# A change to a kernel

A Trainium2 kernel in raw Bass. Each change is traced through the code before it is run; then its result is given, and at the end why.

## The kernel

This version passes the check below.

~~~python
from contextlib import ExitStack
import numpy as np
import concourse.bass as bass
from concourse import mybir
from concourse.bass import IndirectOffsetOnAxis
P = 128
SAMPLES, C, T = 128, 32, 512
PER_TILE = P // C
TILES = SAMPLES // PER_TILE
CHUNKS = T // P
KINDS0, KINDS1 = 16, 32
EXPERTS, R0, R1 = 3, 32, 8
R = R0 + R1
HALF = T // 2 + 1
SCALING = 16.0 / 32.0
LAYERS = 2
RING = 3
FIRST_MIX = 2
MIDDLE = TILES - 2
def fourier_basis():
    t = np.arange(HALF, dtype=np.float64)
    f = np.empty((T, HALF), np.float64)
    f[0] = 1.0 / np.sqrt(T)
    for k in range(1, (T - 1) // 2 + 1):
        angle = 2.0 * np.pi * ((k * t) % T) / T
        f[2 * k - 1] = np.sqrt(2.0 / T) * np.cos(angle)
        f[2 * k] = np.sqrt(2.0 / T) * np.sin(angle)
        f[2 * k, t * 2 % T == 0] = 0.0
    f[T - 1] = np.where(t % 2 == 0, 1.0, -1.0) / np.sqrt(T)
    return np.ascontiguousarray(f.reshape(P, CHUNKS // 2, 2, HALF).transpose(2, 0, 1, 3).astype(np.float32))
def build(nc, x, kinds_in, mix0, w_base, b_base, enc, coefs, masks,
          mix1, sign_bits, scale, basis, out):
    f32, f32r, u8 = mybir.dt.float32, mybir.dt.float32r, mybir.dt.uint8
    i32, u32 = mybir.dt.int32, mybir.dt.uint32
    ALU, ACT = mybir.AluOpType, mybir.ActivationFunctionType
    bf16 = mybir.dt.bfloat16
    x_tiles = x.rearrange("(n s) c t -> n (s c) t", s=PER_TILE)
    out_tiles = out.rearrange("(n s) c t -> n (s c) t", s=PER_TILE)
    mix_rows = [mix.rearrange("k c d -> (k c) d") for mix in (mix0, mix1)]
    ctx = ExitStack()
    with ctx:
        def sb(name, shape, dt):
            return ctx.enter_context(nc.sbuf_tensor(name, shape, dt))
        def bank(name):
            return ctx.enter_context(nc.psum_tensor(name, [P, T], f32))
        def sem(name):
            return ctx.enter_context(nc.semaphore(name))
        kinds = sb("kinds", [P, TILES, LAYERS], i32)
        channel = sb("channel", [P, 1], i32)
        partition = sb("partition", [P, 1], i32)
        row_of = sb("row_of", [P, TILES, LAYERS], i32)
        row_now = sb("row_now", [P, RING, LAYERS], i32)
        gathered = sb("gathered", [P, RING, LAYERS, C], f32)
        blocks = sb("blocks", [P, RING, LAYERS, P], f32)
        idle = sb("idle", [P, T], bf16)
        w_sb = sb("w_sb", [P, CHUNKS, T], f32)
        basis_sb = sb("basis_sb", [P, 2, CHUNKS // 2, HALF], f32)
        coefs_sb = sb("coefs_sb", [P, EXPERTS, CHUNKS * R], f32)
        masks_sb = sb("masks_sb", [P, EXPERTS, CHUNKS * R], u8)
        masked = sb("masked", [P, EXPERTS, CHUNKS * R], f32)
        pair = sb("pair", [P, CHUNKS * R], f32)
        decode = sb("decode", [P, CHUNKS, P], f32)
        enc_sb = sb("enc_sb", [P, T], f32)
        odd_part = sb("odd_part", [P, HALF], f32)
        mirrored = sb("mirrored", [P, HALF], f32)
        constant2 = sb("constant2", [P, 1], f32)
        spectrum = sb("spectrum", [P, T], f32)
        bits_sb = sb("bits_sb", [P, CHUNKS, T], u8)
        a_high = sb("a_high", [P, CHUNKS, T], f32r)
        a_low = sb("a_low", [P, CHUNKS, T], f32r)
        b_sign = sb("b_sign", [P, CHUNKS, T], f32r)
        ident = sb("ident", [P, P], f32)
        bias = sb("bias", [P, T], f32)
        scale_sb = sb("scale_sb", [P, 1], f32)
        warm = sb("warm", [P, 1], f32)
        x_in = sb("x_in", [P, RING, T], f32)
        x1 = sb("x1", [P, RING, T], f32)
        y0_high = sb("y0_high", [P, T], f32r)
        y0_low = sb("y0_low", [P, T], f32r)
        y1_high = sb("y1_high", [P, T], f32r)
        y1_low = sb("y1_low", [P, T], f32r)
        y0_ps, y1_ps, f0_ps, f1_ps = bank("y0_ps"), bank("y1_ps"), bank("f0_ps"), bank("f1_ps")
        a_ps = [bank(f"a_ps{k}") for k in range(CHUNKS)]
        halves = [slice(half * T // 2, (half + 1) * T // 2) for half in range(2)]
        end_ps = [a_ps[half][:, 0:T // 2] for half in range(2)]
        mirror_sides = [slice(0, HALF), slice(HALF, T)]
        odd_ps, even_ps = y1_ps[:, 0:HALF], f1_ps[:, 0:HALF]
        kinds_loaded, partition_ready, channel_ready, row_of_ready = (
            sem("kinds_loaded"), sem("partition_ready"), sem("channel_ready"), sem("row_of_ready"))
        blocks_zero, idle_zero = sem("blocks_zero"), sem("idle_zero")
        w_loaded = [sem(f"w_loaded{half}") for half in range(2)]
        basis_loaded = [sem(f"basis_loaded{parity}") for parity in range(2)]
        coefs_loaded, masks_loaded = sem("coefs_loaded"), sem("masks_loaded")
        enc_loaded, bits_loaded, bias_loaded, scale_loaded = (
            sem("enc_loaded"), sem("bits_loaded"), sem("bias_loaded"), sem("scale_loaded"))
        ident_zero, ident_ready = sem("ident_zero"), sem("ident_ready")
        masked_ready, pair_ready, decode_ready = sem("masked_ready"), sem("pair_ready"), sem("decode_ready")
        enc_zero, decode_zero = sem("enc_zero"), sem("decode_zero")
        odd_done, even_done, odd_ready = sem("odd_done"), sem("even_done"), sem("odd_ready")
        constant_ready, mirrored_ready, spectrum_ready = sem("constant_ready"), sem("mirrored_ready"), sem("spectrum_ready")
        a_done, a_high_ready, a_low_ready, b_ready = sem("a_done"), sem("a_high_ready"), sem("a_low_ready"), sem("b_ready")
        x_loaded = [sem(f"x_loaded{s}") for s in range(RING)]
        stored = [sem(f"stored{s}") for s in range(RING)]
        rows_gathered = [sem(f"rows_gathered{s}") for s in range(RING)]
        rows_named = sem("rows_named")
        expanded = sem("expanded")
        ended = sem("ended")
        biased = sem("biased")
        mixed0, y0_high_ready, y0_low_ready, fed0, x1_ready = (
            sem("mixed0"), sem("y0_high_ready"), sem("y0_low_ready"), sem("fed0"), sem("x1_ready"))
        mixed1, y1_high_ready, y1_low_ready, fed1, out_ready = (
            sem("mixed1"), sem("y1_high_ready"), sem("y1_low_ready"), sem("fed1"), sem("out_ready"))
        block = ctx.enter_context(nc.Block())
        def load_w(queue, half):
            part = slice(2 * half, 2 * half + 2)
            queue.dma_start(w_sb[:, part, :], w_base.rearrange("(c p) d -> p c d", p=P)[:, part, :]).then_inc(w_loaded[half], 16)
        @block.sync
        def _(sp):
            sp.dma_start(coefs_sb[:, :, :], coefs).then_inc(coefs_loaded, 16)
            sp.dma_start(basis_sb[:, 1], basis[1]).then_inc(basis_loaded[1], 16)
            load_w(sp, 0)
            sp.wait_ge(enc_zero, 1)
            sp.dma_start(enc_sb[0:R, :], enc).then_inc(enc_loaded, 16)
            sp.dma_start(bias[:, :], b_base.partition_broadcast(P)).then_inc(bias_loaded, 16)
            sp.dma_start(x_in[:, 1, :], x_tiles[1]).then_inc(x_loaded[1], 16)
            sp.dma_start(bits_sb[:, :, :], sign_bits.rearrange("(c p) f -> p c f", p=P)).then_inc(bits_loaded, 16)
            sp.dma_start(scale_sb[:, :], scale.partition_broadcast(P)).then_inc(scale_loaded, 16)
            sp.dma_start(x_in[:, 2, :], x_tiles[2]).then_inc(x_loaded[2], 16)
            def load(tile, slot):
                sp.wait_ge(mixed0, tile - RING + 1)
                sp.wait_ge(biased, tile - RING + 1)
                sp.dma_start(x_in[:, slot, :], x_tiles[bass.ds(tile, 1)].rearrange("a p t -> (a p) t")
                             ).then_inc(x_loaded[slot], 16)
            def store(tile, slot):
                sp.wait_ge(out_ready, tile + 1)
                sp.dma_start(out_tiles[bass.ds(tile, 1)].rearrange("a p t -> (a p) t"), x1[:, slot, :]
                             ).then_inc(stored[slot], 16)
            looped = (TILES - RING) // RING * RING
            with sp.Fori(0, looped, RING) as base:
                for u in range(RING):
                    load(base + u + RING, u)
                    store(base + u, u)
            for tile in range(looped, TILES - 1):
                if tile + RING < TILES:
                    load(tile + RING, tile % RING)
                store(tile, tile % RING)
            for half, columns in enumerate(halves):
                sp.wait_ge(out_ready, TILES + half)
                sp.dma_start(out_tiles[TILES - 1][:, columns], x1[:, (TILES - 1) % RING, columns]).then_inc(ended, 16)
            for slot in range(RING):
                sp.wait_ge(stored[slot], 16 * len(range(slot, TILES - 1, RING)))
            sp.wait_ge(ended, 32)
        @block.gpsimd
        def _(pool):
            nc.gpsimd.iota(partition[:, :], pattern=[[0, 1]], base=0, channel_multiplier=1).then_inc(partition_ready, 1)
            nc.gpsimd.memset(ident[:, :], 0.0).then_inc(ident_zero, 1)
            pool.wait_ge(ident_zero, 1)
            nc.gpsimd.affine_select(out=ident[:, :], in_=ident[:, :], compare_op=ALU.not_equal, fill=1.0, base=0,
                                    pattern=[[-1, P]], channel_multiplier=1).then_inc(ident_ready, 1)
            nc.gpsimd.memset(enc_sb[:, :], 0.0).then_inc(enc_zero, 1)
            def gather(rows, slot):
                for layer in range(LAYERS):
                    nc.gpsimd.indirect_dma_start(gathered[:, slot, layer, :], None, mix_rows[layer],
                                                 IndirectOffsetOnAxis(rows[:, layer:layer + 1].bitcast(u32), 0)
                                                 ).then_inc(rows_gathered[slot], 16)
            def add_bias(slot, turn):
                pool.wait_ge(x_loaded[slot], 16 * turn + 16)
                nc.gpsimd.tensor_tensor(out=x1[:, slot, :], in0=x_in[:, slot, :], in1=bias[:, :],
                                        op=ALU.add).then_inc(biased, 1)
            def name_rows(tile, slot):
                nc.gpsimd.tensor_copy(row_now[:, slot, :], row_of[:, bass.ds(tile, 1), :].rearrange("p a l -> p (a l)")
                                      ).then_inc(rows_named, 1)
            def prepare(tile, slot, turn, recycled=True, more=True):
                if more:
                    pool.wait_ge(expanded, PER_TILE * (tile + 1))
                    name_rows(tile + RING, slot)
                    pool.wait_ge(rows_named, tile + 1)
                if recycled:
                    pool.wait_ge(stored[slot], 16 * turn)
                add_bias(slot, turn)
                if more:
                    gather(row_now[:, slot, :], slot)
            pool.wait_ge(row_of_ready, 1)
            gather(row_of[:, 0, :], 0)
            for slot in range(1, RING):
                gather(row_of[:, slot, :], slot)
            pool.wait_ge(bias_loaded, 16)
            for slot in range(RING):
                prepare(slot, slot, 0, recycled=False)
            with pool.Fori(1, TILES // RING - 1) as turn:
                for slot in range(RING):
                    prepare(turn * RING + slot, slot, turn)
            for tile in range((TILES // RING - 1) * RING, TILES):
                prepare(tile, tile % RING, tile // RING, more=(tile + RING < TILES))
        @block.scalar
        def _(act):
            act.dma_start(kinds[:, :, :], kinds_in).then_inc(kinds_loaded, 16)
            act.dma_start(masks_sb[:, :, :], masks).then_inc(masks_loaded, 16)
            act.dma_start(basis_sb[:, 0], basis[0]).then_inc(basis_loaded[0], 16)
            load_w(act, 1)
            act.dma_start(x_in[:, 0, :], x_tiles[0]).then_inc(x_loaded[0], 16)
            act.wait_ge(idle_zero, 1)
            nc.scalar.activation(warm[:, :], idle[:, 0:1], ACT.Copy)
            def expand(slot, turn):
                act.wait_ge(rows_gathered[slot], 16 * LAYERS * (turn + 1))
                for j in range(PER_TILE):
                    part = slice(j * C, (j + 1) * C)
                    nc.scalar.activation(blocks[part, slot, :, part], gathered[part, slot, :, :], ACT.Copy).then_inc(expanded, 1)
            act.wait_ge(odd_done, 1)
            nc.scalar.activation(odd_part[:, :], odd_ps, ACT.Copy, scale=SCALING).then_inc(odd_ready, 1)
            act.wait_ge(blocks_zero, 1)
            expand(0, 0)
            def high0(count):
                act.wait_ge(mixed0, count)
                nc.scalar.activation(y0_high[:, :], y0_ps[:, :], ACT.Copy).then_inc(y0_high_ready, 1)
            def high1(count):
                act.wait_ge(mixed1, count)
                nc.scalar.activation(y1_high[:, :], y1_ps[:, :], ACT.Copy).then_inc(y1_high_ready, 1)
            for k in range(CHUNKS):
                if k == FIRST_MIX:
                    high0(1)
                act.wait_ge(a_done, k + 1)
                nc.scalar.activation(a_high[:, k, :], a_ps[k][:, :], ACT.Copy).then_inc(a_high_ready, 1)
            expand(1, 0)
            expand(2, 0)
            high0(2)
            with act.Fori(0, MIDDLE // RING - 1) as turn:
                for u in range(RING):
                    high1(turn * RING + u + 1)
                    expand(u, turn + 1)
                    high0(turn * RING + u + 3)
            for tile in range(MIDDLE - RING, MIDDLE):
                high1(tile + 1)
                if tile + RING < TILES:
                    expand(tile % RING, tile // RING + 1)
                high0(tile + 3)
            high1(TILES - 1)
            high1(TILES)
        @block.vector
        def _(dve):
            nc.vector.memset(idle[:, :], 0.0).then_inc(idle_zero, 1)
            nc.vector.memset(blocks[:, :, :, :], 0.0).then_inc(blocks_zero, 1)
            nc.vector.memset(decode[:, :, :], 0.0).then_inc(decode_zero, 1)
            dve.wait_ge(partition_ready, 1)
            nc.vector.tensor_scalar(channel[:, :], partition[:, :], C - 1, None, ALU.bitwise_and).then_inc(channel_ready, 1)
            dve.wait_ge(channel_ready, 1)
            dve.wait_ge(kinds_loaded, 16)
            nc.vector.tensor_scalar(row_of[:, :, :], kinds[:, :, :], float(C), channel[:, :], ALU.mult, ALU.add).then_inc(row_of_ready, 1)
            dve.wait_ge(coefs_loaded, 16)
            dve.wait_ge(masks_loaded, 16)
            nc.vector.tensor_tensor(out=masked[:, :, :], in0=coefs_sb[:, :, :], in1=masks_sb[:, :, :], op=ALU.mult).then_inc(masked_ready, 1)
            dve.wait_ge(masked_ready, 1)
            nc.vector.tensor_tensor(out=pair[:, :], in0=masked[:, 0, :], in1=masked[:, 1, :], op=ALU.add).then_inc(pair_ready, 1)
            dve.wait_ge(pair_ready, 1)
            dve.wait_ge(decode_zero, 1)
            for first, rank, at in ((0, R0, 0), (CHUNKS * R0, R1, R0)):
                part = slice(first, first + CHUNKS * rank)
                nc.vector.tensor_tensor(out=decode[:, :, at:at + rank], in0=pair[:, part].rearrange("p (q r) -> p q r", r=rank),
                                        in1=masked[:, 2, part].rearrange("p (q r) -> p q r", r=rank), op=ALU.add).then_inc(decode_ready, 1)
            dve.wait_ge(odd_ready, 1)
            nc.vector.tensor_scalar(constant2[:, :], odd_part[:, 0:1], 2.0, None, ALU.mult).then_inc(constant_ready, 1)
            dve.wait_ge(constant_ready, 1)
            nc.vector.tensor_scalar(mirrored[:, :], odd_part[:, :], -1.0, constant2[:, :], ALU.mult, ALU.add).then_inc(mirrored_ready, 1)
            dve.wait_ge(mirrored_ready, 1)
            dve.wait_ge(even_done, 1)
            nc.vector.scalar_tensor_tensor(out=spectrum[:, 0:HALF], in0=even_ps, scalar=SCALING, in1=odd_part[:, :],
                                           op0=ALU.mult, op1=ALU.add).then_inc(spectrum_ready, 1)
            nc.vector.scalar_tensor_tensor(out=spectrum[:, T - 1:HALF - 1:-1], in0=even_ps[:, 1:HALF - 1], scalar=SCALING,
                                           in1=mirrored[:, 1:HALF - 1], op0=ALU.mult, op1=ALU.add).then_inc(spectrum_ready, 1)
            def low0(count):
                dve.wait_ge(y0_high_ready, count)
                nc.vector.tensor_tensor(out=y0_low[:, :], in0=y0_ps[:, :], in1=y0_high[:, :].bitcast(f32),
                                        op=ALU.subtract).then_inc(y0_low_ready, 1)
            def low1(count):
                dve.wait_ge(y1_high_ready, count)
                nc.vector.tensor_tensor(out=y1_low[:, :], in0=y1_ps[:, :], in1=y1_high[:, :].bitcast(f32),
                                        op=ALU.subtract).then_inc(y1_low_ready, 1)
            def residual0(slot, count):
                dve.wait_ge(biased, count)
                dve.wait_ge(fed0, count)
                nc.vector.tensor_tensor(out=x1[:, slot, :], in0=f0_ps[:, :], in1=x1[:, slot, :],
                                        op=ALU.add).then_inc(x1_ready, 1)
            def residual1(slot, count):
                dve.wait_ge(fed1, count)
                nc.vector.scalar_tensor_tensor(out=x1[:, slot, :], in0=f1_ps[:, :], scalar=scale_sb[:, 0:1],
                                               in1=x1[:, slot, :], op0=ALU.mult, op1=ALU.add).then_inc(out_ready, 1)
            for k in range(CHUNKS):
                if k == FIRST_MIX:
                    low0(1)
                dve.wait_ge(a_high_ready, k + 1)
                nc.vector.tensor_tensor(out=a_low[:, k, :], in0=a_ps[k][:, :], in1=a_high[:, k, :].bitcast(f32),
                                        op=ALU.subtract).then_inc(a_low_ready, 1)
            residual0(0, 1)
            dve.wait_ge(bits_loaded, 16)
            nc.vector.tensor_scalar(b_sign[:, :, :], bits_sb[:, :, :], 2.0, -1.0, ALU.mult, ALU.add).then_inc(b_ready, 1)
            low0(2)
            dve.wait_ge(scale_loaded, 16)
            with dve.Fori(1, 1 + MIDDLE, RING) as base:
                for u in range(RING):
                    low1(base + u)
                    residual0((1 + u) % RING, base + u + 1)
                    low0(base + u + 2)
                    residual1(u, base + u)
            low1(TILES - 1)
            residual0((TILES - 1) % RING, TILES)
            dve.wait_ge(fed1, TILES - 1)
            low1(TILES)
            residual1((TILES - 2) % RING, TILES - 1)
            for half, columns in enumerate(halves):
                dve.wait_ge(fed1, TILES + half)
                nc.vector.scalar_tensor_tensor(out=x1[:, (TILES - 1) % RING, columns], in0=end_ps[half], scalar=scale_sb[:, 0:1],
                                               in1=x1[:, (TILES - 1) % RING, columns], op0=ALU.mult, op1=ALU.add).then_inc(out_ready, 1)
        @block.tensor
        def _(pe):
            pe.wait_ge(idle_zero, 1)
            def warm_up(count):
                for _ in range(count):
                    nc.tensor.matmul(f0_ps[:, :], idle[:, 0:P], idle[:, :], start=True, stop=True)
            def turn_w(half):
                pe.wait_ge(w_loaded[half], 16)
                for k in range(CHUNKS):
                    for c in (2 * half, 2 * half + 1):
                        nc.tensor.matmul(a_ps[k][:, c * P:(c + 1) * P], w_sb[:, c, k * P:(k + 1) * P], ident[:, :],
                                         start=(c == 0), stop=False, is_transpose=True, skip_group_check=True)
            warm_up(18)
            pe.wait_ge(decode_ready, 2)
            for parity, to, done in ((0, odd_ps, odd_done), (1, even_ps, even_done)):
                pe.wait_ge(basis_loaded[parity], 16)
                for n in range(CHUNKS // 2):
                    last = nc.tensor.matmul(to, decode[:, 2 * n + parity, :], basis_sb[:, parity, n, :],
                                            start=(n == 0), stop=(n == CHUNKS // 2 - 1))
                last.then_inc(done, 1)
            def mix(to, of, slot, layer):
                for k in range(CHUNKS):
                    last = nc.tensor.matmul(to[:, k * P:(k + 1) * P], of[:, k * P:(k + 1) * P],
                                            blocks[:, slot, layer, :], start=True, stop=True)
                return last
            def mix0_tile(tile, slot, turn):
                pe.wait_ge(x_loaded[slot], 16 * turn + 16)
                pe.wait_ge(expanded, PER_TILE * (tile + 1))
                mix(y0_ps, x_in[:, slot, :], slot, 0).then_inc(mixed0, 1)
            def mix1_tile(tile, slot):
                pe.wait_ge(x1_ready, tile + 1)
                mix(y1_ps, x1[:, slot, :], slot, 1).then_inc(mixed1, 1)
            def feed0(count, first=False):
                pe.wait_ge(y0_high_ready, count)
                def high(k):
                    if first:
                        pe.wait_ge(a_low_ready, k + 1)
                    for a in (a_high, a_low):
                        last = nc.tensor.matmul(f0_ps[:, :], y0_high[:, k * P:(k + 1) * P], a[:, k, :],
                                                start=(k == 0 and a is a_high), stop=(k == CHUNKS - 1 and a is a_low))
                    return last
                for k in range(CHUNKS - 1):
                    high(k)
                pe.wait_ge(y0_low_ready, count)
                if first:
                    pe.wait_ge(a_high_ready, CHUNKS)
                for k in range(CHUNKS):
                    nc.tensor.matmul(f0_ps[:, :], y0_low[:, k * P:(k + 1) * P], a_high[:, k, :], start=False, stop=False)
                high(CHUNKS - 1).then_inc(fed0, 1)
            def feed1_high(count, to=f1_ps[:, :], columns=slice(0, T)):
                pe.wait_ge(y1_high_ready, count)
                for k in range(CHUNKS):
                    nc.tensor.matmul(to, y1_high[:, k * P:(k + 1) * P], b_sign[:, k, columns], start=(k == 0), stop=False)
            def feed1_low(count, to=f1_ps[:, :], columns=slice(0, T)):
                pe.wait_ge(y1_low_ready, count)
                for k in range(CHUNKS):
                    last = nc.tensor.matmul(to, y1_low[:, k * P:(k + 1) * P], b_sign[:, k, columns],
                                            start=False, stop=(k == CHUNKS - 1))
                last.then_inc(fed1, 1)
            pe.wait_ge(ident_ready, 1)
            turn_w(0)
            turn_w(1)
            pe.wait_ge(enc_loaded, 16)
            for k in range(CHUNKS):
                if k == FIRST_MIX:
                    mix0_tile(0, 0, 0)
                for n, columns in enumerate(mirror_sides if k == 0 else [slice(0, T)]):
                    if k == 0:
                        pe.wait_ge(spectrum_ready, n + 1)
                    last = nc.tensor.matmul(a_ps[k][:, columns], enc_sb[:, k * P:(k + 1) * P], spectrum[:, columns],
                                            start=False, stop=True, skip_group_check=True)
                last.then_inc(a_done, 1)
            feed0(1, first=True)
            mix0_tile(1, 1, 0)
            def step(tile, u, turn, first=False):
                mix1_tile(tile - 1, u % RING)
                feed0(tile + 1)
                mix0_tile(tile + 1, (u + 2) % RING, turn)
                if first:
                    pe.wait_ge(b_ready, 1)
                else:
                    pe.wait_ge(out_ready, tile - 1)
                feed1_high(tile)
                feed1_low(tile)
            for u in range(RING):
                step(1 + u, u, (2 + u) // RING, first=(u == 0))
            with pe.Fori(1, MIDDLE // RING) as turn:
                for u in range(RING):
                    step(turn * RING + 1 + u, u, turn + (2 + u) // RING)
            mix1_tile(TILES - 2, (TILES - 2) % RING)
            feed0(TILES)
            pe.wait_ge(out_ready, TILES - 2)
            feed1_high(TILES - 1)
            mix1_tile(TILES - 1, (TILES - 1) % RING)
            feed1_low(TILES - 1)
            for half in range(2):
                feed1_high(TILES, end_ps[half], halves[half])
            for half in range(2):
                feed1_low(TILES, end_ps[half], halves[half])
INPUTS = ["x", "kinds", "L0_cond_weights", "L0_ffn_W_base", "L0_ffn_b_base", "enc", "coefs", "masks",
          "L1_cond_weights", "L1_ffn_kernel", "L1_ffn_scale"]
def by_partition(per_rank0, per_rank1):
    sides = [np.asarray(a).reshape(EXPERTS, P, -1) for a in (per_rank0, per_rank1)]
    return np.concatenate(sides, axis=2).transpose(1, 0, 2)
def kinds_by_partition(kind0, kind1):
    both = np.stack([np.asarray(k).reshape(TILES, PER_TILE) for k in (kind0, kind1)], axis=2)
    return np.repeat(both.transpose(1, 0, 2), C, axis=0)
def kernel(**inputs):
    import concourse.bacc as bacc
    from concourse.bass_utils import run_bass_kernel_spmd
    nc = bacc.Bacc("TRN2", target_bir_lowering=False, num_devices=1)
    inputs["kinds"] = kinds_by_partition(inputs["itok_B_0_15"], inputs["itok_B_0_30"])
    inputs["enc"] = np.concatenate([inputs["L0_ffn_enc0"], inputs["L0_ffn_enc1"]])
    inputs["coefs"] = by_partition(inputs["L0_ffn_coefs0"], inputs["L0_ffn_coefs1"])
    inputs["masks"] = by_partition(inputs["L0_ffn_mask0"], inputs["L0_ffn_mask1"])
    arrays = {name: np.ascontiguousarray(inputs[name]) for name in INPUTS}
    arrays["fourier_basis"] = fourier_basis()
    args = [nc.dram_tensor(f"in_{name}", a.shape, mybir.dt.from_np(a.dtype), kind="ExternalInput").ap()
            for name, a in arrays.items()]
    out = nc.dram_tensor("out_x", (SAMPLES, C, T), mybir.dt.float32, kind="ExternalOutput").ap()
    build(nc, *args, out)
    result = run_bass_kernel_spmd(nc, [{f"in_{name}": a for name, a in arrays.items()}], core_ids=[0])
    return result.results[0]["out_x"]
~~~

## The check

Each version is built for the chip and then run in the instruction-level simulator with its race detector on. The run must end, and the outputs must be finite and agree with the reference within bounds. A version can fail by a data race, a semaphore race, a deadlock, NaN or inf, wrong values, a read of memory that it has not written, or a refusal by the build. The simulator fills memory that was never written with NaN and refuses most reads of bytes that still belong to an earlier tile.

## Change 1, to the kernel above

~~~diff
--- before.py
+++ after.py
@@ -11,23 +11,24 @@
 KINDS0, KINDS1 = 16, 32
 EXPERTS, R0, R1 = 3, 32, 8
 R = R0 + R1
-HALF = T // 2 + 1
+HALF = T // 2
+QUARTER = T // 4 + 1
+ENC_LOW = P // 2
 SCALING = 16.0 / 32.0
 LAYERS = 2
 RING = 3
 FIRST_MIX = 2
 MIDDLE = TILES - 2
 def fourier_basis():
-    t = np.arange(HALF, dtype=np.float64)
-    f = np.empty((T, HALF), np.float64)
+    t = np.arange(QUARTER, dtype=np.float64)
+    f = np.empty((T, QUARTER), np.float64)
     f[0] = 1.0 / np.sqrt(T)
     for k in range(1, (T - 1) // 2 + 1):
         angle = 2.0 * np.pi * ((k * t) % T) / T
         f[2 * k - 1] = np.sqrt(2.0 / T) * np.cos(angle)
         f[2 * k] = np.sqrt(2.0 / T) * np.sin(angle)
-        f[2 * k, t * 2 % T == 0] = 0.0
     f[T - 1] = np.where(t % 2 == 0, 1.0, -1.0) / np.sqrt(T)
-    return np.ascontiguousarray(f.reshape(P, CHUNKS // 2, 2, HALF).transpose(2, 0, 1, 3).astype(np.float32))
+    return np.ascontiguousarray(f.reshape(P, CHUNKS, QUARTER).astype(np.float32))
 def build(nc, x, kinds_in, mix0, w_base, b_base, enc, coefs, masks,
           mix1, sign_bits, scale, basis, out):
     f32, f32r, u8 = mybir.dt.float32, mybir.dt.float32r, mybir.dt.uint8
@@ -54,17 +55,19 @@
         blocks = sb("blocks", [P, RING, LAYERS, P], f32)
         idle = sb("idle", [P, T], bf16)
         w_sb = sb("w_sb", [P, CHUNKS, T], f32)
-        basis_sb = sb("basis_sb", [P, 2, CHUNKS // 2, HALF], f32)
-        coefs_sb = sb("coefs_sb", [P, EXPERTS, CHUNKS * R], f32)
-        masks_sb = sb("masks_sb", [P, EXPERTS, CHUNKS * R], u8)
-        masked = sb("masked", [P, EXPERTS, CHUNKS * R], f32)
-        pair = sb("pair", [P, CHUNKS * R], f32)
-        decode = sb("decode", [P, CHUNKS, P], f32)
+        basis_sb = sb("basis_sb", [P, CHUNKS, QUARTER], f32)
+        coefs_sb = sb("coefs_sb", [P, EXPERTS, CHUNKS, R], f32)
+        masks_sb = sb("masks_sb", [P, EXPERTS, CHUNKS, R], u8)
+        masked = sb("masked", [P, EXPERTS, CHUNKS, R], f32)
+        pair = sb("pair", [P, CHUNKS, R], f32)
+        decode = sb("decode", [P, CHUNKS + 2, 2, ENC_LOW], f32)
         enc_sb = sb("enc_sb", [P, T], f32)
-        odd_part = sb("odd_part", [P, HALF], f32)
-        mirrored = sb("mirrored", [P, HALF], f32)
+        enc_parts = sb("enc_parts", [P, T], f32r)
         constant2 = sb("constant2", [P, 1], f32)
+        sines = sb("sines", [P, 2, QUARTER], f32)
         spectrum = sb("spectrum", [P, T], f32)
+        spectrum_high = sb("spectrum_high", [P, T], f32r)
+        spectrum_low = sb("spectrum_low", [P, T], f32r)
         bits_sb = sb("bits_sb", [P, CHUNKS, T], u8)
         a_high = sb("a_high", [P, CHUNKS, T], f32r)
         a_low = sb("a_low", [P, CHUNKS, T], f32r)
@@ -83,21 +86,24 @@
         a_ps = [bank(f"a_ps{k}") for k in range(CHUNKS)]
         halves = [slice(half * T // 2, (half + 1) * T // 2) for half in range(2)]
         end_ps = [a_ps[half][:, 0:T // 2] for half in range(2)]
-        mirror_sides = [slice(0, HALF), slice(HALF, T)]
-        odd_ps, even_ps = y1_ps[:, 0:HALF], f1_ps[:, 0:HALF]
+        sine_ps = [sums[:, 0:QUARTER] for sums in (y1_ps, y0_ps)]
+        cosine_ps = [sums[:, 0:QUARTER] for sums in (f1_ps, f0_ps)]
         kinds_loaded, partition_ready, channel_ready, row_of_ready = (
             sem("kinds_loaded"), sem("partition_ready"), sem("channel_ready"), sem("row_of_ready"))
         blocks_zero, idle_zero = sem("blocks_zero"), sem("idle_zero")
         w_loaded = [sem(f"w_loaded{half}") for half in range(2)]
-        basis_loaded = [sem(f"basis_loaded{parity}") for parity in range(2)]
+        basis_loaded = sem("basis_loaded")
         coefs_loaded, masks_loaded = sem("coefs_loaded"), sem("masks_loaded")
         enc_loaded, bits_loaded, bias_loaded, scale_loaded = (
             sem("enc_loaded"), sem("bits_loaded"), sem("bias_loaded"), sem("scale_loaded"))
         ident_zero, ident_ready = sem("ident_zero"), sem("ident_ready")
         masked_ready, pair_ready, decode_ready = sem("masked_ready"), sem("pair_ready"), sem("decode_ready")
         enc_zero, decode_zero = sem("enc_zero"), sem("decode_zero")
-        odd_done, even_done, odd_ready = sem("odd_done"), sem("even_done"), sem("odd_ready")
-        constant_ready, mirrored_ready, spectrum_ready = sem("constant_ready"), sem("mirrored_ready"), sem("spectrum_ready")
+        negated, sines_done, cosines_done, sines_ready = (
+            sem("negated"), sem("sines_done"), sem("cosines_done"), sem("sines_ready"))
+        constant_ready, quarters_ready = sem("constant_ready"), sem("quarters_ready")
+        enc_high_ready, enc_low_ready = sem("enc_high_ready"), sem("enc_low_ready")
+        spectrum_high_ready, spectrum_low_ready = sem("spectrum_high_ready"), sem("spectrum_low_ready")
         a_done, a_high_ready, a_low_ready, b_ready = sem("a_done"), sem("a_high_ready"), sem("a_low_ready"), sem("b_ready")
         x_loaded = [sem(f"x_loaded{s}") for s in range(RING)]
         stored = [sem(f"stored{s}") for s in range(RING)]
@@ -116,11 +122,9 @@
             queue.dma_start(w_sb[:, part, :], w_base.rearrange("(c p) d -> p c d", p=P)[:, part, :]).then_inc(w_loaded[half], 16)
         @block.sync
         def _(sp):
-            sp.dma_start(coefs_sb[:, :, :], coefs).then_inc(coefs_loaded, 16)
-            sp.dma_start(basis_sb[:, 1], basis[1]).then_inc(basis_loaded[1], 16)
+            sp.dma_start(coefs_sb[:, :, :, :], coefs).then_inc(coefs_loaded, 16)
+            sp.dma_start(basis_sb[:, :, :], basis).then_inc(basis_loaded, 16)
             load_w(sp, 0)
-            sp.wait_ge(enc_zero, 1)
-            sp.dma_start(enc_sb[0:R, :], enc).then_inc(enc_loaded, 16)
             sp.dma_start(bias[:, :], b_base.partition_broadcast(P)).then_inc(bias_loaded, 16)
             sp.dma_start(x_in[:, 1, :], x_tiles[1]).then_inc(x_loaded[1], 16)
             sp.dma_start(bits_sb[:, :, :], sign_bits.rearrange("(c p) f -> p c f", p=P)).then_inc(bits_loaded, 16)
@@ -152,12 +156,12 @@
             sp.wait_ge(ended, 32)
         @block.gpsimd
         def _(pool):
+            nc.gpsimd.memset(enc_sb[:, :], 0.0).then_inc(enc_zero, 1)
             nc.gpsimd.iota(partition[:, :], pattern=[[0, 1]], base=0, channel_multiplier=1).then_inc(partition_ready, 1)
             nc.gpsimd.memset(ident[:, :], 0.0).then_inc(ident_zero, 1)
             pool.wait_ge(ident_zero, 1)
             nc.gpsimd.affine_select(out=ident[:, :], in_=ident[:, :], compare_op=ALU.not_equal, fill=1.0, base=0,
                                     pattern=[[-1, P]], channel_multiplier=1).then_inc(ident_ready, 1)
-            nc.gpsimd.memset(enc_sb[:, :], 0.0).then_inc(enc_zero, 1)
             def gather(rows, slot):
                 for layer in range(LAYERS):
                     nc.gpsimd.indirect_dma_start(gathered[:, slot, layer, :], None, mix_rows[layer],
@@ -194,9 +198,11 @@
                 prepare(tile, tile % RING, tile // RING, more=(tile + RING < TILES))
         @block.scalar
         def _(act):
+            act.dma_start(masks_sb[:, :, :, :], masks).then_inc(masks_loaded, 16)
             act.dma_start(kinds[:, :, :], kinds_in).then_inc(kinds_loaded, 16)
-            act.dma_start(masks_sb[:, :, :], masks).then_inc(masks_loaded, 16)
-            act.dma_start(basis_sb[:, 0], basis[0]).then_inc(basis_loaded[0], 16)
+            act.wait_ge(enc_zero, 1)
+            for first in (0, ENC_LOW):
+                act.dma_start(enc_sb[first:first + R, :], enc).then_inc(enc_loaded, 16)
             load_w(act, 1)
             act.dma_start(x_in[:, 0, :], x_tiles[0]).then_inc(x_loaded[0], 16)
             act.wait_ge(idle_zero, 1)
@@ -206,8 +212,17 @@
                 for j in range(PER_TILE):
                     part = slice(j * C, (j + 1) * C)
                     nc.scalar.activation(blocks[part, slot, :, part], gathered[part, slot, :, :], ACT.Copy).then_inc(expanded, 1)
-            act.wait_ge(odd_done, 1)
-            nc.scalar.activation(odd_part[:, :], odd_ps, ACT.Copy, scale=SCALING).then_inc(odd_ready, 1)
+            def spectrum_side(half):
+                act.wait_ge(quarters_ready, 2 * half + 2)
+                nc.scalar.activation(spectrum_high[:, halves[half]], spectrum[:, halves[half]], ACT.Copy, scale=SCALING
+                                     ).then_inc(spectrum_high_ready, 1)
+            for n in range(2):
+                act.wait_ge(sines_done, n + 1)
+                nc.scalar.activation(sines[:, n, :], sine_ps[n], ACT.Copy).then_inc(sines_ready, 1)
+            act.wait_ge(enc_loaded, 32)
+            nc.scalar.activation(enc_parts[:, :], enc_sb[:, :], ACT.Copy).then_inc(enc_high_ready, 1)
+            spectrum_side(0)
+            spectrum_side(1)
             act.wait_ge(blocks_zero, 1)
             expand(0, 0)
             def high0(count):
@@ -239,34 +254,45 @@
         @block.vector
         def _(dve):
             nc.vector.memset(idle[:, :], 0.0).then_inc(idle_zero, 1)
-            nc.vector.memset(blocks[:, :, :, :], 0.0).then_inc(blocks_zero, 1)
-            nc.vector.memset(decode[:, :, :], 0.0).then_inc(decode_zero, 1)
+            nc.vector.memset(decode[:, :, :, :], 0.0).then_inc(decode_zero, 1)
             dve.wait_ge(partition_ready, 1)
             nc.vector.tensor_scalar(channel[:, :], partition[:, :], C - 1, None, ALU.bitwise_and).then_inc(channel_ready, 1)
+            dve.wait_ge(coefs_loaded, 16)
+            dve.wait_ge(masks_loaded, 16)
+            nc.vector.tensor_tensor(out=masked[:, :, :, :], in0=coefs_sb[:, :, :, :], in1=masks_sb[:, :, :, :], op=ALU.mult).then_inc(masked_ready, 1)
+            dve.wait_ge(masked_ready, 1)
+            nc.vector.tensor_tensor(out=pair[:, :, :], in0=masked[:, 0, :, :], in1=masked[:, 1, :, :], op=ALU.add).then_inc(pair_ready, 1)
+            dve.wait_ge(pair_ready, 1)
+            dve.wait_ge(decode_zero, 1)
+            nc.vector.tensor_tensor(out=decode[:, 0:CHUNKS, 0, 0:R], in0=pair[:, :, :], in1=masked[:, 2, :, :], op=ALU.add).then_inc(decode_ready, 1)
+            nc.vector.tensor_tensor(out=decode[:, 0:CHUNKS, 1, 0:R], in0=pair[:, :, :], in1=masked[:, 2, :, :], op=ALU.add).then_inc(decode_ready, 1)
+            dve.wait_ge(decode_ready, 2)
+            nc.vector.tensor_scalar(decode[:, CHUNKS:, :, 0:R], decode[:, 1:3, :, 0:R], -1.0, None, ALU.mult).then_inc(negated, 1)
             dve.wait_ge(channel_ready, 1)
             dve.wait_ge(kinds_loaded, 16)
             nc.vector.tensor_scalar(row_of[:, :, :], kinds[:, :, :], float(C), channel[:, :], ALU.mult, ALU.add).then_inc(row_of_ready, 1)
-            dve.wait_ge(coefs_loaded, 16)
-            dve.wait_ge(masks_loaded, 16)
-            nc.vector.tensor_tensor(out=masked[:, :, :], in0=coefs_sb[:, :, :], in1=masks_sb[:, :, :], op=ALU.mult).then_inc(masked_ready, 1)
-            dve.wait_ge(masked_ready, 1)
-            nc.vector.tensor_tensor(out=pair[:, :], in0=masked[:, 0, :], in1=masked[:, 1, :], op=ALU.add).then_inc(pair_ready, 1)
-            dve.wait_ge(pair_ready, 1)
-            dve.wait_ge(decode_zero, 1)
-            for first, rank, at in ((0, R0, 0), (CHUNKS * R0, R1, R0)):
-                part = slice(first, first + CHUNKS * rank)
-                nc.vector.tensor_tensor(out=decode[:, :, at:at + rank], in0=pair[:, part].rearrange("p (q r) -> p q r", r=rank),
-                                        in1=masked[:, 2, part].rearrange("p (q r) -> p q r", r=rank), op=ALU.add).then_inc(decode_ready, 1)
-            dve.wait_ge(odd_ready, 1)
-            nc.vector.tensor_scalar(constant2[:, :], odd_part[:, 0:1], 2.0, None, ALU.mult).then_inc(constant_ready, 1)
+            nc.vector.memset(blocks[:, :, :, :], 0.0).then_inc(blocks_zero, 1)
+            dve.wait_ge(sines_ready, 1)
+            nc.vector.tensor_scalar(constant2[:, :], sines[:, 0, 0:1], 2.0, None, ALU.mult).then_inc(constant_ready, 1)
             dve.wait_ge(constant_ready, 1)
-            nc.vector.tensor_scalar(mirrored[:, :], odd_part[:, :], -1.0, constant2[:, :], ALU.mult, ALU.add).then_inc(mirrored_ready, 1)
-            dve.wait_ge(mirrored_ready, 1)
-            dve.wait_ge(even_done, 1)
-            nc.vector.scalar_tensor_tensor(out=spectrum[:, 0:HALF], in0=even_ps, scalar=SCALING, in1=odd_part[:, :],
-                                           op0=ALU.mult, op1=ALU.add).then_inc(spectrum_ready, 1)
-            nc.vector.scalar_tensor_tensor(out=spectrum[:, T - 1:HALF - 1:-1], in0=even_ps[:, 1:HALF - 1], scalar=SCALING,
-                                           in1=mirrored[:, 1:HALF - 1], op0=ALU.mult, op1=ALU.add).then_inc(spectrum_ready, 1)
+            dve.wait_ge(cosines_done, 1)
+            nc.vector.tensor_tensor(out=spectrum[:, 0:QUARTER], in0=cosine_ps[0], in1=sines[:, 0, :], op=ALU.add).then_inc(quarters_ready, 1)
+            dve.wait_ge(cosines_done, 2)
+            dve.wait_ge(sines_ready, 2)
+            nc.vector.scalar_tensor_tensor(out=spectrum[:, HALF:QUARTER - 1:-1], in0=cosine_ps[1][:, 0:QUARTER - 1], scalar=constant2[:, :],
+                                           in1=sines[:, 1, 0:QUARTER - 1], op0=ALU.add, op1=ALU.subtract).then_inc(quarters_ready, 1)
+            nc.vector.tensor_tensor(out=spectrum[:, HALF + 1:HALF + QUARTER], in0=cosine_ps[1][:, 1:QUARTER], in1=sines[:, 1, 1:QUARTER],
+                                    op=ALU.add).then_inc(quarters_ready, 1)
+            nc.vector.scalar_tensor_tensor(out=spectrum[:, T - 1:HALF + QUARTER - 1:-1], in0=cosine_ps[0][:, 1:QUARTER - 1], scalar=constant2[:, :],
+                                           in1=sines[:, 0, 1:QUARTER - 1], op0=ALU.add, op1=ALU.subtract).then_inc(quarters_ready, 1)
+            dve.wait_ge(enc_high_ready, 1)
+            nc.vector.tensor_tensor(out=enc_parts[ENC_LOW:, :], in0=enc_sb[ENC_LOW:, :], in1=enc_parts[ENC_LOW:, :].bitcast(f32),
+                                    op=ALU.subtract).then_inc(enc_low_ready, 1)
+            for half, columns in enumerate(halves):
+                dve.wait_ge(spectrum_high_ready, half + 1)
+                nc.vector.scalar_tensor_tensor(out=spectrum_low[:, columns], in0=spectrum[:, columns], scalar=SCALING,
+                                               in1=spectrum_high[:, columns].bitcast(f32), op0=ALU.mult, op1=ALU.subtract
+                                               ).then_inc(spectrum_low_ready, 1)
             def low0(count):
                 dve.wait_ge(y0_high_ready, count)
                 nc.vector.tensor_tensor(out=y0_low[:, :], in0=y0_ps[:, :], in1=y0_high[:, :].bitcast(f32),
@@ -322,14 +348,18 @@
                     for c in (2 * half, 2 * half + 1):
                         nc.tensor.matmul(a_ps[k][:, c * P:(c + 1) * P], w_sb[:, c, k * P:(k + 1) * P], ident[:, :],
                                          start=(c == 0), stop=False, is_transpose=True, skip_group_check=True)
-            warm_up(18)
+            warm_up(13)
             pe.wait_ge(decode_ready, 2)
-            for parity, to, done in ((0, odd_ps, odd_done), (1, even_ps, even_done)):
-                pe.wait_ge(basis_loaded[parity], 16)
-                for n in range(CHUNKS // 2):
-                    last = nc.tensor.matmul(to, decode[:, 2 * n + parity, :], basis_sb[:, parity, n, :],
-                                            start=(n == 0), stop=(n == CHUNKS // 2 - 1))
-                last.then_inc(done, 1)
+            pe.wait_ge(basis_loaded, 16)
+            def of_basis(to, first, second):
+                nc.tensor.matmul(to, decode[:, first, :, :], basis_sb[:, first, :], start=True, stop=False)
+                return nc.tensor.matmul(to, decode[:, second, :, :], basis_sb[:, (1, 2)[second - CHUNKS] if second >= CHUNKS else second, :],
+                                        start=False, stop=True)
+            of_basis(sine_ps[0], 0, 2).then_inc(sines_done, 1)
+            pe.wait_ge(negated, 1)
+            of_basis(sine_ps[1], 0, 5).then_inc(sines_done, 1)
+            of_basis(cosine_ps[0], 3, 1).then_inc(cosines_done, 1)
+            of_basis(cosine_ps[1], 3, 4).then_inc(cosines_done, 1)
             def mix(to, of, slot, layer):
                 for k in range(CHUNKS):
                     last = nc.tensor.matmul(to[:, k * P:(k + 1) * P], of[:, k * P:(k + 1) * P],
@@ -372,14 +402,20 @@
             pe.wait_ge(ident_ready, 1)
             turn_w(0)
             turn_w(1)
-            pe.wait_ge(enc_loaded, 16)
+            pe.wait_ge(enc_low_ready, 1)
             for k in range(CHUNKS):
                 if k == FIRST_MIX:
                     mix0_tile(0, 0, 0)
-                for n, columns in enumerate(mirror_sides if k == 0 else [slice(0, T)]):
+                rows = slice(k * P, (k + 1) * P)
+                for n, columns in enumerate(halves if k == 0 else [slice(0, T)]):
                     if k == 0:
-                        pe.wait_ge(spectrum_ready, n + 1)
-                    last = nc.tensor.matmul(a_ps[k][:, columns], enc_sb[:, k * P:(k + 1) * P], spectrum[:, columns],
+                        pe.wait_ge(spectrum_high_ready, n + 1)
+                    nc.tensor.matmul(a_ps[k][:, columns], enc_parts[:, rows], spectrum_high[:, columns],
+                                     start=False, stop=False, skip_group_check=True)
+                for n, columns in enumerate(halves if k == 0 else [slice(0, T)]):
+                    if k == 0:
+                        pe.wait_ge(spectrum_low_ready, n + 1)
+                    last = nc.tensor.matmul(a_ps[k][:, columns], enc_parts[0:ENC_LOW, rows], spectrum_low[0:ENC_LOW, columns],
                                             start=False, stop=True, skip_group_check=True)
                 last.then_inc(a_done, 1)
             feed0(1, first=True)
@@ -412,8 +448,8 @@
 INPUTS = ["x", "kinds", "L0_cond_weights", "L0_ffn_W_base", "L0_ffn_b_base", "enc", "coefs", "masks",
           "L1_cond_weights", "L1_ffn_kernel", "L1_ffn_scale"]
 def by_partition(per_rank0, per_rank1):
-    sides = [np.asarray(a).reshape(EXPERTS, P, -1) for a in (per_rank0, per_rank1)]
-    return np.concatenate(sides, axis=2).transpose(1, 0, 2)
+    both = np.concatenate([np.asarray(per_rank0), np.asarray(per_rank1)], axis=2)
+    return both.reshape(EXPERTS, P, CHUNKS, R).transpose(1, 0, 2, 3)
 def kinds_by_partition(kind0, kind1):
     both = np.stack([np.asarray(k).reshape(TILES, PER_TILE) for k in (kind0, kind1)], axis=2)
     return np.repeat(both.transpose(1, 0, 2), C, axis=0)
~~~

### Trace

1. The hunks, in order.
   - Constants: `HALF` 257→256, `QUARTER` = 129, `ENC_LOW` = 64. The basis becomes [128, 4, 129].
   - SBUF: `decode` [P, 6, 2, 64], `enc_parts`, `sines`, `spectrum_high`, `spectrum_low`. `odd_part` and `mirrored` go.
   - PSUM: views of `y1_ps`, `y0_ps`, `f1_ps`, `f0_ps`, 129 columns each. Semaphores are renamed and added.
   - sync: coefs and basis in one DMA each; the enc load leaves.
   - gpsimd: the memset of `enc_sb` moves first.
   - scalar: two enc loads, two sine copies, `enc_parts`, two scaled spectrum copies.
   - vector: decode twice, negation, four quarters, `enc_parts` low, spectrum lows. The blocks memset moves later.
   - tensor: `of_basis` four times, 13 warm-ups, split-precision enc products.
   - host: `by_partition` keeps rows as [P, CHUNKS, R].

2. Which frequencies fall in each chunk? Row 4p+c goes to chunk c. Chunk 0 holds the constant (row 0) and sines of even k. Chunk 1 holds rows 4p+1 = 2k-1, so odd-k cosines. Chunk 2 holds odd-k sines. Chunk 3 holds even-k cosines, with row 511 as k=256. With K the constant, write Se, Co, So, Ce for the sums. The host reshape `(EXPERTS, P, CHUNKS, R)` of a [3, 512, 40] array gives the same row 4p+c. It rests on three-dimensional inputs whose middle axis is T; `setup_inputs` is not printed.

3. Do the four products match the mirror identities? `of_basis(sine_ps[0], 0, 2)` is K+Se+So. `(…, 0, 5)` uses decode 5, the negative of chunk 2, with basis `(1, 2)[1]` = 2: K+Se-So. `cosine_ps[0]` is Ce+Co. `cosine_ps[1]` uses decode 4 and basis 1: Ce-Co.
   At t the sum is sines0+cos0, written to 0..128.
   At 256-t even sines and odd cosines flip: K-Se+So+Ce-Co = cos1 + 2K - sines1, which is op0 add, op1 subtract. The slice `HALF:QUARTER - 1:-1` is 256..129, 128 elements, against `0:QUARTER - 1`, 128 elements.
   At 256+t: K+Se-So+Ce-Co = sines1+cos1, at 257..384, 128 elements against 1..128.
   At 512-t: cos0+2K-sines0, at 511..385, 127 elements against 1..127.
   The four parts cover 512 columns once. `constant2` is twice sines0 at t=0, where every sine is 0, so it is 2K. The removed zeroing line concerned t=256, outside the new range, and t=0, already zero.

4. Is SCALING applied once? The quarters are unscaled. `spectrum_high` is the rounded copy of 0.5·spectrum, and `spectrum_low` is spectrum·0.5 minus that high. Both are consistent.

5. Does the enc product hold? The stationary `decode[:, first, :, :]` has 2·64 = 128 contiguous columns, so the spectrum appears on partitions 0..39 and 64..103, with zeros elsewhere. The memset covers all six blocks, and the negation writes only 0:R. `enc_sb` holds enc at 0..39 and at 64..103. After the copy and the subtract, `enc_parts` holds the high at 0..63 and the low at 64..127. The 128-row product gives high·high + low·high; the 64-row product adds high·low. Only low·low is missing, the same order the main feed drops. Both operands are f32r and produced as f32r by their writers. The second matmul starts at partition 0 on both operands.

6. Does accumulation survive? `turn_w` writes a_ps[k] with start only at c=0. The Trainium skill, on PSUM, states that an fp32 transpose sets the written bits, and that a matmul without the first flag adds where the bit is set. Columns 0..511 all have their bit set before the enc products, which all use start=False. For k=0 the two halves are disjoint columns, neither clearing bits. The 128-row and 64-row matmuls share row group 0, so they are not two disjoint row tiles in one bank.

7. Are the decode writes ordered? The masked and pair results are each waited for. Both decode adds increment `decode_ready`; the negation waits for 2, as PE does. PE reads blocks 0 and 2 while DVE writes only 4 and 5, and it waits `negated` before using 5 or 4. Shapes [P,2,2,40] agree on both sides.

8. Could PSUM banks collide? PE writes y1, then y0, f1, f0. ACT reads y1 after `sines_done` 1 and y0 after 2. DVE reads f1 after `cosines_done` 1, while PE may write f0, another bank; f0 is read after 2. No small bank is read by two engines. Warm-ups on f0 precede cosine 1 on the in-order PE.
   The first rewrite is `mix0_tile(0, 0, 0)` into y0, after PE waited `spectrum_high_ready` 2. ACT raises that after `quarters_ready` 4, itself after both sine reads and all four DVE reads. Thus `feed0` on f0, then mix1 on y1 and f1, are covered too.

9. Is spectrum read too early? `spectrum_side(0)` waits for 2: quarters 1 and 2 cover 0..256, and it reads 0..255. DVE may then be writing 257 onward, disjoint. Side 1 waits for 4. DVE's own later reads of spectrum come after `spectrum_high_ready`, which implies those quarters completed. `constant2` is covered by `constant_ready`, and sines by `sines_ready` 1 and 2.

10. Who guards `enc_sb` and `enc_parts`? The Pool memset raises `enc_zero`; ACT waits before issuing both DMAs. They share `enc_loaded`, and a partial count would be ambiguous, but the only wait is the full 32. ACT copies afterward and raises `enc_high_ready`; DVE waits, subtracts elementwise in place at partition 64, inputs in the same quadrant. PE waits `enc_low_ready`, which includes ACT's write. PE waits `spectrum_low_ready` 1 and 2 in k=0, so k≥1 needs none.

11. Could the new order deadlock? ACT needs sines from PE, which need decode from DVE, which needs coefs and masks (masks issued first on ACT). DVE then needs kinds, already issued by ACT before its `enc_zero` wait. Pool's memset waits on nothing. ACT emits `enc_high_ready` without DVE's later work; its spectrum sides need quarters, which precede DVE's `enc_high_ready` wait. `blocks_zero` is raised before DVE waits on sines. Pool's gather needs `row_of_ready`, also raised earlier. No cycle appears.

12. Legality and space: the 129 fp32 columns fit one 2 KiB bank. Reverse slices of this kind were already built. SBUF grows about 4 KiB on a total below 100 KiB. The stationary operand with two free dims is contiguous, and the Trainium skill gives no rule against it.

13. Weighing: no fault follows from the printed lines. The riskiest new access is PE's rewrite of y0 and f0, closed by `pe.wait_ge(spectrum_high_ready, n + 1)` at n=1. Residual risk lies in the unprinted input shapes and the builder's view of the multi-dimensional operands. The version is expected to pass.

Verdict before the run: it passes the check (chance of passing: 86 in 100).

### Result

The version passed the check.

## Why change 1 passed

A near version failed with a data race:

~~~text
PsumBankConflict: PSUM bank conflict (core 0): DVE READ(f1_ps) and the earlier PE WRITE(f1_ps) both use PSUM bank 3, partitions 0-31, and nothing orders them: the earlier instruction is PE instruction #21 and engine DVE is only synchronized with PE instructions through #19.
Prior Instruction I-575 :  PE Matmult out=[dt.float32@f1_ps_set+256:[[512, 128], [1, 129]]] in=[dt.float32@basis_sb_set+129:[[516, 128], [1, 129]], dt.float32@decode_set+512:[[768, 128], [1, 128]]] start_tensor_calc=False stop_tensor_calc=True tile_size=(128, 128) tile_position=(0, 0)  update:S[cosines_done]++1
[cut]
~~~

From that version to this one:

~~~diff
--- before.py
+++ after.py
@@ -87,6 +87,6 @@
         halves = [slice(half * T // 2, (half + 1) * T // 2) for half in range(2)]
         end_ps = [a_ps[half][:, 0:T // 2] for half in range(2)]
-        sine_ps = [y1_ps[:, n * HALF:n * HALF + QUARTER] for n in range(2)]
-        cosine_ps = [f1_ps[:, n * HALF:n * HALF + QUARTER] for n in range(2)]
+        sine_ps = [sums[:, 0:QUARTER] for sums in (y1_ps, y0_ps)]
+        cosine_ps = [sums[:, 0:QUARTER] for sums in (f1_ps, f0_ps)]
         kinds_loaded, partition_ready, channel_ready, row_of_ready = (
             sem("kinds_loaded"), sem("partition_ready"), sem("channel_ready"), sem("row_of_ready"))
@@ -217,6 +217,7 @@
                 nc.scalar.activation(spectrum_high[:, halves[half]], spectrum[:, halves[half]], ACT.Copy, scale=SCALING
                                      ).then_inc(spectrum_high_ready, 1)
-            act.wait_ge(sines_done, 2)
-            nc.scalar.activation(sines[:, :, :], y1_ps[:, :].rearrange("p (n t) -> p n t", n=2)[:, :, 0:QUARTER], ACT.Copy).then_inc(sines_ready, 1)
+            for n in range(2):
+                act.wait_ge(sines_done, n + 1)
+                nc.scalar.activation(sines[:, n, :], sine_ps[n], ACT.Copy).then_inc(sines_ready, 1)
             act.wait_ge(enc_loaded, 32)
             nc.scalar.activation(enc_parts[:, :], enc_sb[:, :], ACT.Copy).then_inc(enc_high_ready, 1)
@@ -278,4 +279,5 @@
             nc.vector.tensor_tensor(out=spectrum[:, 0:QUARTER], in0=cosine_ps[0], in1=sines[:, 0, :], op=ALU.add).then_inc(quarters_ready, 1)
             dve.wait_ge(cosines_done, 2)
+            dve.wait_ge(sines_ready, 2)
             nc.vector.scalar_tensor_tensor(out=spectrum[:, HALF:QUARTER - 1:-1], in0=cosine_ps[1][:, 0:QUARTER - 1], scalar=constant2[:, :],
                                            in1=sines[:, 1, 0:QUARTER - 1], op0=ALU.add, op1=ALU.subtract).then_inc(quarters_ready, 1)
~~~

The easiest place to break was PSUM bank sharing among the four basis products. DVE reads `cosine_ps[0]` after `dve.wait_ge(cosines_done, 1)`, while PE may still be writing `cosine_ps[1]`. The line `cosine_ps = [sums[:, 0:QUARTER] for sums in (f1_ps, f0_ps)]` puts the two in different banks, so a count of 1 is enough.

The near version cut both from `f1_ps`, at column `n * HALF`. Its message names the PE write at `f1_ps_set+256`, with `basis_sb_set+129` and `decode_set+512`. That is the second matmul of `of_basis(cosine_ps[1], 3, 4)`. DVE was synchronized only through #19, while this write is #21. The columns are disjoint but the bank is the same.

The deciding rule is on a skill page and in the message: accesses by two engines to one bank and quadrant must be ordered, whichever columns they touch. The page reports wrong data and an error on trn2 for such overlaps. This pair was not run on a chip.

The later rewrites of `y0_ps` and `f0_ps` follow PE's wait for `spectrum_high_ready` 2, which follows `quarters_ready` 4 and therefore all these reads.

The trace in hindsight. Step 8 decided it: f1 is read after `cosines_done` 1, "while PE may write f0, another bank". That is exactly the separation the near version lacked.

One detail in step 8 is false: "mix1 on y1 and f1". `mix1_tile` writes only `y1_ps`; `f1_ps` is written by `feed1_high` and `feed1_low`. Both come later on PE than the same wait, so the conclusion stands.

Step 3's 129 + 128 + 128 + 127 columns recount to 512, and step 12's growth to 4096 bytes.

Step 2 rested on input shapes from the unprinted `setup_inputs`, and step 12 closed operand legality partly on the absence of a rule. The pass settles both for the build and simulator only.

To carry over. When a change splits a PSUM result into parts that another engine reads after partial semaphore counts, check that the parts still being written lie in a different bank or quadrant; disjoint columns of one bank and quadrant do not separate them.
